# A change to a kernel

A Trainium2 kernel in Tile for eight cores. Each change is traced through the code before it is run; then its result is given, and at the end why.

## The inputs

From the reference program:

~~~python
kernel_name = 'mk_macaron_d1_jaxref_r8_c119d0'
~~~

The reference program's inputs, by name, type and shape, before any split over the cores:

~~~text
L0_attn_hidden_states: bfloat16 [4, 512, 256]
L0_attn_wq_a: bfloat16 [256, 64]
L0_attn_q_a_norm_w: bfloat16 [64]
L0_attn_wq_b: bfloat16 [64, 2048]
L0_attn_wkv_a: bfloat16 [256, 128]
L0_attn_kv_a_norm_w: bfloat16 [64]
L0_attn_wkv_b: bfloat16 [64, 2048]
L0_attn_wo: bfloat16 [1024, 256]
L0_ffn_gate_kernel: bfloat16 [256, 8]
L0_ffn_w0_kernel: bfloat16 [8, 256, 512]
L0_ffn_w1_kernel: bfloat16 [8, 256, 512]
L0_ffn_wo_kernel: bfloat16 [8, 512, 256]
~~~

## The kernel

This version passes the check below. Parts that the changes do not touch are left out, as marked.

~~~python
import contextlib
import functools
import math
import ml_dtypes
import numpy as np
import concourse.bass as bass
from concourse import mybir
from concourse.libnrt import (
    PhysicalAddress,
    get_dma_mask_from_physical,
    logical_to_physical_core_id,
)
P = 128
BF = mybir.dt.bfloat16
F32 = mybir.dt.float32
I32 = mybir.dt.int32
ACT = mybir.ActivationFunctionType
ALU = mybir.AluOpType
NE, EMB, MLP, NH, T = 8, 256, 512, 16, 256
NP = NH // 2
SCALE = 128 ** -0.5
KVW = 512 + 130
CAP = 64
CAP1 = 56
ALL = [list(range(8))]
EXPSET = "natural_log_exp_and_others"
def input_shard_spec():
    return {"L0_attn_hidden_states": (("core_a", "core_b"), "hbm", None)}
def _rope_tables():
    dim, seq, base, factor, orig = 64, 512, 10000.0, 40.0, 512
    def mscale(scale, m):
        return 1.0 if scale <= 1 else 0.1 * m * math.log(scale) + 1.0
# ... lines 33 to 35 left out
    def corr(n):
        return dim * math.log(orig / (n * 2 * math.pi)) / (2 * math.log(base))
# ... lines 38 to 49 left out
def _phys(logical, node):
    return logical_to_physical_core_id(logical, node, trn_type="TRN2")
def kernel(tc, ins, outs):
    nc = tc.nc
    V, S, G, PE, SP = nc.vector, nc.scalar, nc.gpsimd, nc.tensor, nc.sync
    ET = mybir.EngineType
# ... lines 56 to 81 left out
    ):
        peer = ap_.tile([P, KVW], BF, name="peer")
        gat = ap_.tile([P, 8, 2, EMB], BF, name="gat")
        dwarm = wp.tile([P, 512], BF, name="dwarm")
# ... lines 86 to 91 left out
        x_sb = ap_.tile([P, 2, EMB], BF, name="x_sb")
        cst = wp.tile([P, 320], BF, name="cst")
        idb, tri, iota = cst[:, 0:128], cst[:, 128:256], cst[:, 256:320]
        SP.dma_start(out=x_sb[:, 0, :], in_=x_in[0, 0:P])
        wg16 = wp.tile([P, 2, NE], BF, name="wg16")
        S.dma_start(out=x_sb[:, 1, :], in_=x_in[0, P:T])
        S.dma_start(out=cst[:], in_=cst_d[:, :])
        wgf = wp.tile([P, 2, 2, NE], F32, name="wgf")
        ones = wp.tile([P, P], BF, name="ones")
        idf = wp.tile([P, P], F32, name="idf")
        G.memset(ones[:], 1.0)
        w0 = [wp.tile([P, 2, MLP], BF, name=f"w0_{e}") for e in range(NE)]
        w1 = [wp.tile([P, 2, MLP], BF, name=f"w1_{e}") for e in range(NE)]
        wo = [wp.tile([P, 4, EMB], BF, name=f"wo_{e}") for e in range(NE)]
        def load_expert(e, out_proj=True):
            SP.dma_start(out=w0[e][:], in_=ins["L0_ffn_w0_kernel"][e].rearrange("(k p) m -> p k m", p=P))
            SP.dma_start(out=w1[e][:], in_=ins["L0_ffn_w1_kernel"][e].rearrange("(k p) m -> p k m", p=P))
            if out_proj:
                load_out(e)
        def load_out(e):
            SP.dma_start(out=wo[e][:], in_=ins["L0_ffn_wo_kernel"][e].rearrange("(k p) m -> p k m", p=P))
        wqn = wp.tile([64, NH, 64], BF, name="wqn")
        WA = wp.tile([P, 4, 4, 64], BF, name="WA")
        wkn = wp.tile([64, NH, 64], BF, name="wkn")
        wvn = wp.tile([64, NH, 64], BF, name="wvn")
        wao = wp.tile([P, NP, EMB], BF, name="wao")
        wa = wp.tile([P, 2, 192], BF, name="wa")
        wac = wp.tile([P, 2, 256], BF, name="wac")
        nw = wp.tile([P, 2], BF, name="nw")
        ktab = wp.tile([P, 2, 2, 64], F32, name="ktab")
        qtab = wp.tile([P, 3, T], F32, name="qtab")
# ... lines 123 to 147 left out
        mhalf = wp.tile([P, 2], F32, name="mhalf")
        eps5 = wp.tile([P, 1], F32, name="eps5")
        nmu = wp.tile([P, 2], F32, name="nmu")
        dum = wp.tile([P, 8], F32, name="dum")
        kc = wp.tile([P, 2], BF, name="kc")
# ... lines 153 to 156 left out
        def table(func, dep):
            S.activation(out=dum[0:1, 0:1], in_=dep, func=func)
        def rsqrt_pool(dst, var, eps):
            ve = wk.tile(list(var.shape), F32, name="ve")
            V.tensor_scalar(out=ve[:], in0=var, scalar1=eps, scalar2=None, op0=ALU.add)
            G.tensor_tensor(out=dst, in0=ve[:], in1=mhalf[:, 0:var.shape[1]], op=ALU.pow)
        def rsqrt_act(dst, var, eps):
            ln = wk.tile(list(var.shape), F32, name="lnv")
            S.activation(out=ln[:], in_=var, func=ACT.Ln, bias=eps[:])
            S.activation(out=dst, in_=ln[:], func=ACT.Exp, scale=-0.5)
        def warm(n, cols=512):
            t = ps.tile([P, 512], F32, name="h")
            for _ in range(n):
                PE.matmul(out=t[:, 0:cols], lhsT=dwarm[:, 0:128], rhs=dwarm[:, 0:cols], start=True, stop=True)
        def ln_stats(src):
            st = wk.tile([P, 6], F32, name="bnst")
            mv = wk.tile([P, 2], F32, name="mv")
            V.bn_stats(out=st[:], in_=src)
            V.bn_aggr(out=mv[:], in_=st[:])
            return mv
        fsl = ap_.tile([P, 2, T], BF, name="fsl")
        fit = ap_.tile([P, 4, T], BF, name="fit")
        fs = ap_.tile([P, 32], F32, name="fs")
        class Ffn:
            def __init__(self, src, tag, final):
                self.src, self.tag, self.final = src, tag, final
                self.acc = [src[:, t, :] for t in range(2)]
                def pair(shape, dt, name):
                    return [ap_.tile(shape, dt, name=f"{name}{tag}{t}") for t in range(2)]
                self.xTT = ap_.tile([P, 2, 2, P], BF, name="xT" + tag)
# ... lines 187 to 191 left out
                self.ohwT = pair([P, 4, P], BF, "ohwT")
                self.its, self.h1, self.ys, self.mv = {}, {}, {}, {}
                self.gt, self.xg, self.yp, self.th = {}, {}, {}, {}
                self.sx = None
                self.cap = CAP1 if tag == "a" else CAP
                self.itp = [ap_.tile([P, 4, P], BF, name=f"it{tag}{e}") if e else None for e in range(4 if tag == "a" else NE)]
                if tag == "a":
                    self.itp[0] = ap_.tile([P, 4, P], BF, name="ita0")
                    for it in self.itp:
                        G.memset(it[:].rearrange("p m (a c) -> p m a c", a=2)[:, :, :, CAP1:CAP], 0.0)
                self.yp[0] = [wk.tile([P, EMB], BF, name=f"yp{t}") for t in range(2)]
                for t in range(2):
                    G.memset(self.yp[0][t][64 * t:64 * t + 64], 0.0)
            def stats(self, t):
                mv = ln_stats(self.src[:, t, :])
                rstd = wk.tile([P, 2], F32, name="rstd")
                rsqrt_pool(rstd[:, 0:1], mv[:, 1:2], 1e-5)
                self.mv[t] = mv, rstd
            def rhalf(self, t):
                rstd = self.mv[t][1]
                G.tensor_scalar(out=rstd[:, 1:2], in0=rstd[:, 0:1], scalar1=-0.5, scalar2=None, op0=ALU.mult)
            def norm(self, t):
                mv, rstd = self.mv[t]
                V.tensor_scalar(out=self.xh[t][:], in0=self.src[:, t, :], scalar1=mv[:, 0:1], scalar2=rstd[:, 0:1],
                                op0=ALU.subtract, op1=ALU.mult)
            def flip(self, t, cp=None, big=False):
                pT = ps.tile([P, 2, P], BF, name="h") if big else pm.tile([P, 2, P], BF, name="m")
                for k in range(2):
                    PE.transpose(out=pT[:, k, :], in_=self.xh[t][:, k * P:(k + 1) * P], identity=idb)
                (cp or V.tensor_copy)(out=self.xT[t], in_=pT[:])
            def gate_t(self, t, cp):
                pT = pm.tile([P, 2, P], self.src.dtype, name="m")
                for k in range(2):
                    PE.transpose(out=pT[:, k, :], in_=self.src[:, t, k * P:(k + 1) * P], identity=idb if self.src.dtype == BF else idf[:])
                cp(out=self.gT[t][:], in_=pT[:])
            def gate_mm(self, t):
                lgp = self.gt[t] = pm.tile([P, NE], F32, name="m")
                for k in range(2):
                    PE.matmul(out=lgp[:], lhsT=self.gT[t][:, k, :], rhs=wgf[:, t, k, :], start=(k == 0), stop=(k == 1))
            def gate_a(self, t):
                m8 = wk.tile([P, 8], F32, name="m8")
                V.max(out=m8[:], in_=self.gt[t][:])
                self.gt[t] = self.gt[t], m8
            def gate_b(self, t, th=True):
                lg, m8 = self.gt[t]
                V.tensor_scalar(out=self.mkb[t][:], in0=lg[:], scalar1=m8[:, 1:2], scalar2=0.25, op0=ALU.is_ge, op1=ALU.mult)
                self.lgm = getattr(self, "lgm", {})
                lgs = wk.tile([P, NE], F32, name="lgs")
                V.tensor_copy(out=lgs[:], in_=lg[:])
                self.lgm[t] = lgs, m8
                if th:
                    self.gate_th(t)
            def gate_th(self, t):
                lg, m8 = self.lgm[t]
                rstd = self.mv[t][1]
                nb = wk.tile([P, 1], F32, name="nb")
                V.tensor_scalar(out=nb[:], in0=m8[:, 0:1], scalar1=m8[:, 1:2], scalar2=rstd[:, 1:2], op0=ALU.add, op1=ALU.mult)
                self.th[t] = wk.tile([P, NE], F32, name="th")
                S.activation(out=self.th[t][:], in_=lg[:], func=ACT.Tanh, bias=nb[:], scale=rstd[:, 0:1])
            def gate_p(self, t):
                pos = pm.tile([P, NE], F32, name="m")
                PE.matmul(out=pos[:], lhsT=tri, rhs=self.mkb[t][:], start=True, stop=True)
                self.gt[t] = pos
            def gate_c(self, t):
                pos = self.gt[t]
                pm_ = wk.tile([P, NE], BF, name="posm")
                V.scalar_tensor_tensor(out=pm_[:], in0=self.mkb[t][:], scalar=-128.0, in1=pos[:], op0=ALU.mult, op1=ALU.add)
                self.gt[t] = pm_
            def gate_w(self, t):
                V.scalar_tensor_tensor(out=self.cw[t][:], in0=self.th[t][:], scalar=1.0, in1=self.mkb[t][:], op0=ALU.add, op1=ALU.mult)
            def gate_d(self, t):
                V.tensor_tensor(out=self.oh[t][:], in0=iota.unsqueeze(1).to_broadcast([P, NE, CAP]),
                                in1=self.gt[t][:].unsqueeze(2).to_broadcast([P, NE, CAP]), op=ALU.is_equal)
            def gate_e(self, t):
                G.tensor_tensor(out=self.ohw[t][:], in0=self.oh[t][:],
                                in1=self.cw[t][:].unsqueeze(2).to_broadcast([P, NE, CAP]), op=ALU.mult)
            def flip_oh(self, t):
                pT = pm.tile([P, 4, P], BF, name="m")
                for p in range(4):
                    PE.transpose(out=pT[:, p, :], in_=self.ohw[t][:, 2 * p:2 * p + 2, :].rearrange("p a b -> p (a b)"), identity=idb)
                V.tensor_copy(out=self.ohwT[t][:], in_=pT[:])
            def _hid(self, key, e, rhs, mid=None):
                for w, wt in enumerate((w0[e], w1[e])):
                    hp = ps.tile([P, 4, P], F32, name="h")
# ... lines 276 to 278 left out
                                      start=(k == 0), stop=(k == 1))
                    if w == 0:
                        sl = self.sl = wk.tile([P, 4, P], BF, name="sl")
                        S.activation(out=sl[:], in_=hp[:], func=ACT.Silu)
                        if mid is not None:
                            mid()
                self.h1[key] = hp, sl
            def hid_part(self, hp, wt, t, ms):
                for m in ms:
                    for k in range(2):
                        PE.matmul(out=hp[:, m, :], lhsT=wt[:, k, m * P:(m + 1) * P], rhs=self.xT[t][:, k, :],
                                  start=(k == 0), stop=(k == 1))
            def hid(self, e, t, mid=None):
                self._hid((e, t), e, lambda k: self.xT[t][:, k, :], mid)
            def mul(self, *key):
                hp, sl = self.h1.pop(key)
                it = self.its[key] = wk.tile([P, 4, P], BF, name="it")
                V.tensor_tensor(out=it[:], in0=hp[:], in1=sl[:], op=ALU.mult)
            def proj(self, *key):
                it = self.its.pop(key)
                if key not in self.ys:
                    self.ys[key] = pm.tile([P, EMB], F32, name="m")
                y = self.ys[key]
                for m in range(4):
                    PE.matmul(out=y[:], lhsT=it[:, m, :], rhs=wo[key[0]][:, m, :], start=(m == 0), stop=(m == 3))
            def add(self, e, t):
                y = self.ys.pop((e, t))
                dst = wk.tile([P, EMB], F32, name="accs")
                col = e ^ t
                V.scalar_tensor_tensor(out=dst[:], in0=y[:], scalar=self.cw[t][:, col:col + 1], in1=self.acc[t],
                                       op0=ALU.mult, op1=ALU.add)
                self.acc[t] = dst[:]
            def gather(self, p):
                xg = pm.tile([P, 2, 2, P], F32, name="m")
                first = 1 if p == 0 else 0
                for t in range(2):
                    for k in range(2):
                        for i in range(first, 2):
                            off = (i ^ t) * CAP
                            PE.matmul(out=xg[:, i, k, off:off + CAP1], lhsT=self.xh[t][:, k * P:(k + 1) * P],
                                      rhs=self.oh[t][:, 2 * p + (i ^ t), 0:CAP1], start=True, stop=True)
                x = self.xg[p] = wk.tile([P, 2, 2, P], BF, name="xgs")
                v = [a[:].rearrange("p i k (h c) -> p (i k) h c", c=CAP)[:, 2 * first:4, :, 0:CAP1] for a in (x, xg)]
                S.copy(out=v[0], in_=v[1])
            def shid(self, e):
                p, i = e // 2, e % 2
                def cut(a):
                    return a.rearrange("p (h c) -> p h c", c=CAP)[:, :, 0:CAP1]
                for w, wt in enumerate((w0[e], w1[e])):
                    hp = ps.tile([P, 4, P], F32, name="h")
                    for m in range(4):
                        for k in range(2):
                            PE.matmul(out=cut(hp[:, m, :]), lhsT=wt[:, k, m * P:(m + 1) * P], rhs=cut(self.xg[p][:, i, k, :]),
                                      start=(k == 0), stop=(k == 1))
                    if w == 0:
                        sl = wk.tile([P, 4, P], BF, name="sl")
                        S.activation(out=self.cut4(sl), in_=self.cut4(hp), func=ACT.Silu)
                self.h1[e,] = hp, sl
            def cut4(self, a):
                return a[:].rearrange("p m (h c) -> p (m h) c", c=CAP)[:, :, 0:CAP1]
            def smul(self, e):
                hp, sl = self.h1.pop((e,))
                it = self.its[e,] = self.itp[e % 4]
                V.tensor_tensor(out=self.cut4(it), in0=self.cut4(hp), in1=self.cut4(sl), op=ALU.mult)
            def gatherh(self, p, t):
                xg = pm.tile([P, 2, 2, CAP], F32, name="m")
                first = 1 if p == 0 else 0
                for k in range(2):
                    for i in range(first, 2):
                        PE.matmul(out=xg[:, i, k, :], lhsT=self.xh[t][:, k * P:(k + 1) * P],
                                  rhs=self.oh[t][:, 2 * p + (i ^ t), :], start=True, stop=True)
                x = self.xg[p, t] = wk.tile([P, 2, 2, CAP], BF, name="xgh")
                S.copy(out=x[:, first:2], in_=xg[:, first:2])
            def flowh(self, e, t):
                p, i = e // 2, e % 2
                hp = ps.tile([P, 2, 4, CAP], F32, name="h")
                for w, wt in enumerate((w0[e], w1[e])):
                    for m in range(4):
                        for k in range(2):
                            PE.matmul(out=hp[:, w, m, :], lhsT=wt[:, k, m * P:(m + 1) * P], rhs=self.xg[p, t][:, i, k, :],
                                      start=(k == 0), stop=(k == 1))
                sl = wk.tile([P, 4, CAP], BF, name="slh")
                S.activation(out=sl[:], in_=hp[:, 0], func=ACT.Silu)
                self.h1[e, t, "h"] = hp, sl
            def mulh(self, e, t):
                hp, sl = self.h1.pop((e, t, "h"))
                if (e,) not in self.its:
                    self.its[e,] = self.itp[e]
                off = (e % 2 ^ t) * CAP
                V.tensor_tensor(out=self.its[e,][:, :, off:off + CAP], in0=hp[:, 1], in1=sl[:], op=ALU.mult)
            def yout(self, e, cps=None):
                p, i = e // 2, e % 2
                y = self.ys.pop((e,))
                if i == 0:
                    self.yp[p] = [wk.tile([P, EMB], BF, name=f"yp{t}") for t in range(2)]
                yp = self.yp[p]
                cp = S.copy if self.tag == "b" else V.tensor_copy
                c0, c1 = cps or (cp, cp)
                c0(out=yp[1 - i][64:128], in_=y[64:128])
                c1(out=yp[i][0:64], in_=y[0:64])
            def scatter(self, p, ts=(0, 1)):
                if p == 0:
                    self.sx = pm.tile([P, 2, EMB], F32, name="m")
                for t in ts:
                    PE.matmul(out=self.sx[:, t, :], lhsT=self.ohwT[t][:, p, :], rhs=self.yp[p][t][:],
                              start=(p == 0 and t == 0), stop=(p == 3), skip_group_check=True)
            def finish(self, t):
                V.tensor_tensor(out=self.final[:, t, :], in0=self.sx[:, t, :], in1=self.acc[t], op=ALU.add)
            def flag(self, bad=None):
                fl = pm.tile([1, 48], F32, name="m")
                n = 14
                for lo, t, c0, c1 in ((0, 0, 1, 8), (7, 1, 2, 8), (13, 1, 0, 1)):
                    PE.matmul(out=fl[:, lo:lo + c1 - c0], lhsT=kc[:, 0:1], rhs=self.mkb[t][:, c0:c1], start=True, stop=True)
                if bad is not None:
                    n = 46
                    PE.matmul(out=fl[:, 14:46], lhsT=kc[:, 1:2], rhs=bad, start=True, stop=True)
                fi = ap_.tile([1, 1], I32, name="flag" + self.tag)
                V.tensor_reduce(out=fi[:], in_=fl[:, 0:n], axis=mybir.AxisListType.X, op=ALU.max)
                return fi
            def dense(self, experts, clear, hp=None):
                hp = hp or [[ps.tile([P, 2, T], F32, name="h") for _ in range(2)] for _ in range(2)]
                for e in experts:
                    for w, wt in enumerate((w0[e], w1[e])):
                        for m in range(4):
                            for k in range(2):
                                PE.matmul(out=hp[m // 2][w][:, m % 2, :].rearrange("p (t c) -> p t c", t=2),
                                          lhsT=wt[:, k, m * P:(m + 1) * P], rhs=self.xTT[:, :, k, :], start=(k == 0), stop=(k == 1))
                    for j in range(2):
                        S.activation(out=fsl[:], in_=hp[j][0][:], func=ACT.Silu)
                        V.tensor_tensor(out=fit[:, 2 * j:2 * j + 2, :], in0=hp[j][1][:], in1=fsl[:], op=ALU.mult)
                    for t in range(2):
                        y = hp[t][0][:, 0, :]
                        for m in range(4):
                            PE.matmul(out=y, lhsT=fit[:, m, t * P:(t + 1) * P], rhs=wo[e][:, m, :], start=(m == 0), stop=(m == 3))
                        col = e ^ t
                        V.scalar_tensor_tensor(out=self.acc[t], in0=y, scalar=self.cw[t][:, col:col + 1], in1=self.acc[t],
                                               op0=ALU.mult, op1=ALU.add)
                if clear:
                    V.memset(self.sx[:], 0.0)
                    for t in range(2):
                        V.memset(self.ohwT[t][:], 0.0)
            def regate(self, t, tp, lgt):
                lg, gp = lgt[:, 0, 0:NE], lgt[:, 1, :].rearrange("p (k c) -> p k c", k=2)
                V.bn_stats(out=fs[:, 0:6], in_=self.src[:, t, :])
                V.bn_aggr(out=fs[:, 6:8], in_=fs[:, 0:6])
                S.activation(out=fs[:, 9:10], in_=fs[:, 7:8], func=ACT.Ln, bias=eps5[:])
                S.activation(out=fs[:, 8:9], in_=fs[:, 9:10], func=ACT.Exp, scale=-0.5)
                V.tensor_scalar(out=self.xh[t][:], in0=self.src[:, t, :], scalar1=fs[:, 6:7], scalar2=fs[:, 8:9], op0=ALU.subtract, op1=ALU.mult)
                for k in range(2):
                    PE.transpose(out=tp[:, k, :], in_=self.xh[t][:, k * P:(k + 1) * P], identity=idb)
                    PE.transpose(out=gp[:, k, :], in_=self.src[:, t, k * P:(k + 1) * P], identity=idf[:])
                V.tensor_copy(out=self.xT[t], in_=tp[:, 0:2, :])
                V.tensor_copy(out=self.gT[t][:], in_=gp)
                for k in range(2):
                    PE.matmul(out=lg, lhsT=self.gT[t][:, k, :], rhs=wgf[:, t, k, :], start=(k == 0), stop=(k == 1))
                V.max(out=fs[:, 10:18], in_=lg)
                V.tensor_scalar(out=self.mkb[t][:], in0=lg, scalar1=fs[:, 11:12], scalar2=0.25, op0=ALU.is_ge, op1=ALU.mult)
                V.tensor_scalar(out=fs[:, 0:1], in0=fs[:, 10:11], scalar1=fs[:, 11:12], scalar2=-0.5, op0=ALU.add, op1=ALU.mult)
                V.tensor_scalar(out=fs[:, 0:1], in0=fs[:, 0:1], scalar1=fs[:, 8:9], scalar2=None, op0=ALU.mult)
                S.activation(out=fs[:, 24:32], in_=lg, func=ACT.Tanh, bias=fs[:, 0:1], scale=fs[:, 8:9])
                V.scalar_tensor_tensor(out=self.cw[t][:], in0=fs[:, 24:32], scalar=1.0, in1=self.mkb[t][:], op0=ALU.add, op1=ALU.mult)
                V.tensor_copy(out=self.acc[t], in_=self.src[:, t, :])
            def sum_sx(self, t):
                dst = wk.tile([P, EMB], F32, name="accs")
                V.tensor_tensor(out=dst[:], in0=self.sx[:, t, :], in1=self.acc[t], op=ALU.add)
                self.acc[t] = dst[:]
            def add_fin(self, e, t):
                col = e ^ t
                V.scalar_tensor_tensor(out=self.final[:, t, :], in0=self.ys.pop((e, t))[:], scalar=self.cw[t][:, col:col + 1],
                                       in1=self.acc[t], op0=ALU.mult, op1=ALU.add)
            def sparse(self, hooks):
                def flow(e):
                    self.shid(e)
                    self.smul(e)
                def down(e):
                    self.proj(e)
                    self.yout(e)
                def hook(k):
                    for fn in hooks.get(k, ()):
                        fn()
                self.gather(1)
                flow(1)
                hook(1)
                flow(2)
                hook(2)
                down(1)
                flow(3)
                hook(3)
                self.gather(2)
                self.scatter(0)
                down(2)
                flow(4)
                hook(4)
                down(3)
                flow(5)
                hook(5)
                self.gather(3)
                self.scatter(1)
                down(4)
                flow(6)
                hook(6)
                down(5)
                flow(7)
                self.scatter(2)
                hook(7)
        qsc = wp.tile([P, 1], F32, name="qsc")
        ksc = wp.tile([P, 2], F32, name="ksc")
        vsc = wp.tile([P, 1], F32, name="vsc")
        WB = wp.tile([P, 4, 2, 64], BF, name="WB")
        WkBD = wp.tile([P, NP, 128], BF, name="WkBD")
        WvBD = wp.tile([P, NP, 128], BF, name="WvBD")
        WqT = wp.tile([P, NP, 64], BF, name="WqT")
        Wvo = wp.tile([P, NP, EMB], BF, name="Wvo")
        def prep_pool():
            G.memset(eps5[:], 1e-5)
            for t in range(2):
                G.tensor_scalar(out=nmu[:, t:t + 1], in0=f1.mv[t][0][:, 0:1], scalar1=-1.0, scalar2=None, op0=ALU.mult)
            G.memset(WkBD[:], 0.0)
            G.memset(WvBD[:], 0.0)
            G.memset(ksc[:], 1.0)
        def prep_sc():
            G.tensor_scalar(out=qsc[:], in0=nw[:, 0:1], scalar1=8.0 * SCALE, scalar2=None, op0=ALU.mult)
            G.tensor_scalar(out=vsc[:], in0=nw[:, 1:2], scalar1=8.0, scalar2=None, op0=ALU.mult)
            G.tensor_scalar(out=ksc[64:128, 0:1], in0=nw[64:128, 1:2], scalar1=8.0, scalar2=None, op0=ALU.mult)
            G.tensor_scalar(out=ksc[0:64, 1:2], in0=nw[0:64, 1:2], scalar1=8.0, scalar2=None, op0=ALU.mult)
        def sum_wa():
            ws = pm.tile([P, 192], F32, name="m")
            for k in range(2):
                PE.matmul(out=ws[:], lhsT=ones[:], rhs=wa[:, k, :], start=(k == 0), stop=(k == 1))
            return ws
        def prep_wa(ws):
            V.scalar_tensor_tensor(out=wac[:, :, 0:192], in0=ws[:].unsqueeze(1).to_broadcast([P, 2, 192]), scalar=-1.0 / EMB,
                                   in1=wa[:], op0=ALU.mult, op1=ALU.add)
            raw = wac[:, :, 128:192].rearrange("p k (j o) -> p k j o", o=2)
            rot = wac[:, :, 192:256].rearrange("p k (j o) -> p k j o", o=2)
            G.tensor_scalar(out=rot[:, :, :, 0], in0=raw[:, :, :, 1], scalar1=-1.0, scalar2=None, op0=ALU.mult)
            G.tensor_copy(out=rot[:, :, :, 1], in_=raw[:, :, :, 0])
        def prep_wb(h0, h1):
            for h in range(2):
                qpe = WA[:, h0:h1, 3 * h, :].rearrange("r g (j o) -> r g j o", o=2)
                wb = WB[:, h0:h1, h, :].rearrange("r g (j o) -> r g j o", o=2)
                G.tensor_scalar(out=wb[:, :, :, 0], in0=qpe[:, :, :, 1], scalar1=-1.0, scalar2=None, op0=ALU.mult)
                G.tensor_copy(out=wb[:, :, :, 1], in_=qpe[:, :, :, 0])
        def prep_flip(src):
            tq = pm.tile([P, NP, 64], BF, name="m") if src is wqn else ps.tile([P, NP, 64], BF, name="h")
            for q in range(NP):
                PE.transpose(out=tq[:, q, :], in_=src[:, 2 * q:2 * q + 2, :].rearrange("r h d -> r (h d)"), identity=idb[0:64, 0:64])
            return tq
        def prep_bd(tq, dst, swap, cps):
            cps[0](out=dst[0:64, :, swap:swap + 64], in_=tq[0:64])
            cps[1](out=dst[64:128, :, 64 - swap:128 - swap], in_=tq[64:128])
        wsp = {}
        def prep_ws(g, evac=True):
            mp = wsp[g] = ps.tile([64, 4, 128], F32, name="h")
            for q in range(4):
                PE.matmul(out=mp[:, q, :], lhsT=WqT[:, g * 4 + q, :], rhs=WkBD[:, g * 4 + q, :], start=True, stop=True)
            if evac:
                WSc(g)
        def WSc(g):
            mp = wsp[g][:].rearrange("r (a p) n -> r a p n", p=2)
            for p in range(2):
                S.copy(out=WA[64 * p:64 * p + 64, g * 2:g * 2 + 2, 1:3, :].rearrange("r g b c -> r g (b c)"), in_=mp[:, :, p, :])
        def prep_wvo(g, act):
            vp = ps.tile([P, 2, EMB], F32, name="h")
            for q in range(2):
                PE.matmul(out=vp[:, q, :], lhsT=WvBD[:, g * 2 + q, :], rhs=wao[:, g * 2 + q, :], start=True, stop=True)
            if act:
                S.activation(out=Wvo[:, g * 2:g * 2 + 2, :], in_=vp[:], func=ACT.Copy, scale=vsc[:])
            else:
                V.tensor_scalar(out=Wvo[:, g * 2:g * 2 + 2, :], in0=vp[:], scalar1=vsc[:], scalar2=None, op0=ALU.mult)
        table(ACT.Silu, dum[0:1, 1:2])
        x1 = ap_.tile([P, 2, EMB], F32, name="x1")
        f1 = Ffn(x_sb, "a", x1)
        warm(7)
        f1.stats(0)
        f1.stats(1)
        f1.rhalf(0)
        f1.rhalf(1)
        f1.gate_t(0, S.copy)
        f1.gate_t(1, S.copy)
        wsum = pm.tile([P, NE], F32, name="m")
        for k in range(2):
# ... lines 561 to 564 left out
        for o in range(2):
            V.tensor_copy(out=wgf[:, 1].rearrange("p k (a o) -> p k a o", o=2)[:, :, :, o],
                          in_=wgf[:, 0].rearrange("p k (a o) -> p k a o", o=2)[:, :, :, 1 - o])
        warm(1)
        f1.flip(0, S.copy)
        f1.norm(1)
        f1.gate_mm(0)
        f1.flip(1, S.copy)
        f1.gate_mm(1)
        f1.gate_a(0)
        f1.hid(0, 0, mid=lambda: (f1.gate_b(0), f1.gate_p(0)))
# ... lines 576 to 584 left out
        f1.gate_w(0)
        f1.gate_w(1)
        f1.gate_e(0)
        f1.gate_e(1)
        G.tensor_copy(out=idf[:], in_=idb)
        f1.gather(0)
        f1.mul(0, 1)
        fl1 = f1.flag()
        prep_pool()
        x2T = ap_.tile([P, 2, 2, P], BF, name="x2T")
        mine = ap_.tile([P, KVW], BF, name="mine")
        cm = mine[:, 512:642].rearrange("p (t c) -> p t c", t=2)
        keyT = mine[:, 0:512].rearrange("p (h k) -> p h k", h=2)
        qcp = ap_.tile([P, 2, 2, 64], BF, name="qcp")
        kcat = ap_.tile([P, 2, 192], BF, name="kcat")
        kAB = ap_.tile([P, 2, 2, 64], F32, name="kAB")
        qlT = ap_.tile([P, 2, P], BF, name="qlT")
        ssq = ap_.tile([P, 2, 2], F32, name="ssq")
        rst = ap_.tile([P, 2, 2], F32, name="rst")
        junk = ap_.tile([P, 2, 2, 64], F32, name="junk")
        xc = ap_.tile([P, 2, EMB], BF, name="xc")
        lats, latp, st2, lnv = {}, {}, {}, {}
        G.memset(cm[:, :, 64:65], 1.0)
        ve2 = ap_.tile([P, 2], F32, name="ve2")
        rs2 = ap_.tile([P, 2], F32, name="rs2")
        epq = ap_.tile([P, 2], F32, name="epq")
        def lat_aggr(t):
            mv = wk.tile([P, 2], F32, name="mv")
            V.bn_aggr(out=mv[:], in_=st2[t][:])
            V.tensor_scalar(out=ve2[:, t:t + 1], in0=mv[:, 1:2], scalar1=1e-5, scalar2=None, op0=ALU.add)
        def lat_rs():
            G.tensor_tensor(out=rs2[:], in0=ve2[:], in1=mhalf[:], op=ALU.pow)
            V.tensor_scalar(out=epq[:], in0=ve2[:], scalar1=64e-6, scalar2=None, op0=ALU.mult)
        def lat_center(t):
            S.activation(out=xc[:, t, :], in_=x1[:, t, :], func=ACT.Identity, bias=nmu[:, t:t + 1])
        def lat_stats(t):
            st2[t] = wk.tile([P, 6], F32, name="bnst")
            V.bn_stats(out=st2[t][:], in_=x1[:, t, :])
        def lat_flip(t, cp):
            pT = pm.tile([P, 2, P], BF, name="m")
            for k in range(2):
                PE.transpose(out=pT[:, k, :], in_=xc[:, t, k * P:(k + 1) * P], identity=idb)
            cp(out=x2T[:, t], in_=pT[:])
        def lat_mm(t):
            lq = lats[t] = pm.tile([P, P], F32, name="m")
            lp = latp[t] = ps.tile([P, 2, 64], F32, name="h")
            for k in range(2):
                PE.matmul(out=lq[:], lhsT=x2T[:, t, k, :], rhs=wac[:, k, 0:128], start=(k == 0), stop=(k == 1))
            for k in range(2):
                PE.matmul(out=lp[:].rearrange("p c d -> p (c d)"), lhsT=x2T[:, t, k, :], rhs=wac[:, k, 128:256], start=(k == 0), stop=(k == 1))
        def lat_sq(t):
            for i in range(2):
                S.activation(out=junk[:, t, i], in_=lats[t][:, i * 64:i * 64 + 64], func=ACT.Square, accum_out=ssq[:, t, i:i + 1])
        def lat_ln(t):
            lnv[t] = wk.tile([P, 2], F32, name="lnv")
            S.activation(out=lnv[t][:], in_=ssq[:, t, :], func=ACT.Ln, bias=epq[:, t:t + 1])
        def lat_exp(t):
            S.activation(out=rst[:, t, :], in_=lnv[t][:], func=ACT.Exp, scale=-0.5)
        def lat_pe(t):
            V.scalar_tensor_tensor(out=kAB[:, t], in0=latp[t][:], scalar=rs2[:, t:t + 1], in1=ktab[:, t], op0=ALU.mult, op1=ALU.mult)
        def lat_pa(t):
            V.tensor_tensor(out=kcat[:, t, :].rearrange("p (a d) -> p a d", d=64)[:, 0:3:2, :],
                            in0=kAB[:, t, 0:1, :].to_broadcast([P, 2, 64]), in1=kAB[:, t, 1:2, :].to_broadcast([P, 2, 64]), op=ALU.add)
        def lat_scale_q(t):
            V.tensor_scalar(out=qcp[:, t], in0=lats[t][:, 0:64].unsqueeze(1).to_broadcast([P, 2, 64]), scalar1=rst[:, t, 0:1], scalar2=None, op0=ALU.mult)
        def lat_scale_k(t):
            V.tensor_scalar(out=kcat[:, t, 64:128], in0=lats[t][:, 64:128], scalar1=rst[:, t, 1:2], scalar2=None, op0=ALU.mult)
        def lat_cm(t):
            G.tensor_copy(out=cm[:, t, 0:64], in_=kcat[:, t, 64:128])
        def lat_k(t, act):
            kT = pm.tile([P, 2, P], BF, name="m")
            PE.transpose(out=kT[:, 0, :], in_=kcat[:, t, 0:128], identity=idb)
            PE.transpose(out=kT[:, 1, :], in_=kcat[:, t, 64:192], identity=idb)
            for h in range(2):
                dst = keyT[:, h, t * P:(t + 1) * P]
                if act:
                    S.activation(out=dst, in_=kT[:, h, :], func=ACT.Copy, scale=ksc[:, h:h + 1])
                else:
                    V.tensor_scalar(out=dst, in0=kT[:, h, :], scalar1=ksc[:, h:h + 1], scalar2=None, op0=ALU.mult)
        def lat_q(t):
            qT = pm.tile([P, P], BF, name="m")
            PE.transpose(out=qT[:], in_=qcp[:, t].rearrange("p a d -> p (a d)"), identity=idb)
            S.activation(out=qlT[:, t, :], in_=qT[:], func=ACT.Copy, scale=qsc[:])
        def guard1():
            rv1 = nc.values_load(fl1[0:1, 0:1], engines=[ET.PE, ET.Activation, ET.DVE])
            for lo, hi in ((1, 5), (5, 8)):
                with tc.If(rv1 > CAP1, preferred_fallthrough_block=False):
                    f1.dense(range(lo, hi), hi == 8)
                    S.preload_act_table_set(EXPSET)
        fl = {}
        def flips(**kw):
            for k, w in kw.items():
                fl[k] = prep_flip(w)
        hooks1 = {
            1: [lambda: f1.proj(0, 0), lambda: f1.flip_oh(0), lambda: f1.proj(0, 1)],
            2: [lambda: f1.add(0, 0), lambda: f1.flip_oh(1)],
            3: [lambda: f1.add(0, 1)],
        }
        f1.sparse(hooks1)
        S.preload_act_table_set(EXPSET)
        f1.proj(6)
        wsm = sum_wa()
        f1.proj(7)
        f1.yout(6, (S.copy, S.copy))
        prep_wa(wsm)
        f1.yout(7, (S.copy, S.copy))
        flips(q=wqn)
        f1.scatter(3)
        guard1()
        S.copy(out=WqT[:], in_=fl["q"][:])
        f1.finish(0)
        f1.finish(1)
        lat_center(0)
        lat_center(1)
        flips(k=wkn)
        lat_stats(0)
        lat_stats(1)
        qt = ap_.tile([P, 2, 2, NP, P], BF, name="qt")
        ex = {}
        ctxT = [ap_.tile([P, NP, P], BF, name=f"ctxT{t}") for t in range(2)]
        rcs = ap_.tile([P, 8, 4], F32, name="rcs")
        rcl = ap_.tile([P, 32], F32, name="rcl")
        bad = ap_.tile([P, 32], BF, name="bad")
        x2 = ap_.tile([P, 2, EMB], F32, name="x2")
        ctxn = {}
        def qprep(u, add_eng):
            t, g = u // 4, u % 4
            rb = [pm.tile([P, 3, P], F32, name="m") for _ in range(2)]
            wa4 = WA[:, g].rearrange("r b c -> r (b c)")
            for i, w in enumerate((wa4[:, 0:128], wa4[:, 128:256], WB[:, g].rearrange("r h c -> r (h c)"))):
                for p in range(2):
                    lo = 64 * p
                    PE.matmul(out=rb[p][:, i, :], lhsT=w[lo:lo + 64], rhs=qlT[lo:lo + 64, t, :], start=True, stop=True)
            ts = slice(t * P, (t + 1) * P)
            tb = wk.tile([P, 2, P], BF, name="tb")
            for p in range(2):
                V.tensor_tensor(out=tb[:, p], in0=rb[p][:, 2, :], in1=qtab[:, 2, ts], op=ALU.mult)
                V.tensor_tensor(out=qt[:, t, :, 2 * g + p, :], in0=rb[p][:, 0:2, :], in1=qtab[:, 0:2, ts], op=ALU.mult)
            gs = slice(2 * g, 2 * g + 2)
            for h in range(2):
                hs = slice(64 * h, 64 * h + 64)
                add_eng.tensor_tensor(out=qt[hs, t, h, gs, :], in0=qt[hs, t, h, gs, :], in1=tb[hs], op=ALU.add)
        def score(u, s, kv):
            t, g = u // 4, u % 4
            x = ex[u, s] = wk.tile([P, 2, 2, 2, P], BF, name=f"ex{s}")
            for kt in range(2):
                sc = ps.tile([P, 2, 2, P], F32, name="h")
                for h in range(2):
                    PE.matmul(out=sc[:, h], lhsT=kv[:, h * T + kt * P:h * T + (kt + 1) * P],
                              rhs=qt[:, t, h, 2 * g:2 * g + 2, :], start=True, stop=True)
                S.activation(out=x[:, kt], in_=sc[:], func=ACT.Exp)
        def ctx(u):
            cx = pm.tile([P, 2, 2, 65], F32, name="m")
            for p in range(2):
                for h in range(2):
                    for j in range(4):
                        kv = (mine, peer)[j // 2]
                        PE.matmul(out=cx[:, p, h, :], lhsT=ex[u, j // 2][:, j % 2, h, p, :],
                                  rhs=kv[:, 512 + (j % 2) * 65:512 + (j % 2) * 65 + 65],
                                  start=(j == 0), stop=(j == 3))
            rc = rcs[:, u, :].rearrange("p (a b c) -> p a b c", a=2, b=2)
            V.reciprocal(out=rc, in_=cx[:, :, :, 64:65])
            cn = ctxn[u] = wk.tile([P, 2, 2, 64], BF, name="ctxn")
            V.tensor_tensor(out=cn[:], in0=cx[:, :, :, 0:64], in1=rc.to_broadcast([P, 2, 2, 64]), op=ALU.mult)
        def flipc(u, cp=V.tensor_copy, big=False):
            t, g = u // 4, u % 4
            cT = ps.tile([P, 2, P], BF, name="h") if big else pm.tile([P, 2, P], BF, name="m")
            for p in range(2):
                PE.transpose(out=cT[:, p, :], in_=ctxn[u][:, p].rearrange("p h d -> p (h d)"), identity=idb)
            cp(out=ctxT[t][:, 2 * g:2 * g + 2, :], in_=cT[:])
        aos = {}
        def wvo(t, g0, g1):
            if g0 == 0:
                aos[t] = ps.tile([P, EMB], F32, name="h") if t else pm.tile([P, EMB], F32, name="m")
            for q in range(2 * g0, 2 * g1):
                PE.matmul(out=aos[t][:], lhsT=ctxT[t][:, q, :], rhs=Wvo[:, q, :], start=(q == 0), stop=(q == NP - 1))
            if g1 == 4:
                V.tensor_tensor(out=x2[:, t, :], in0=aos[t][:], in1=x1[:, t, :], op=ALU.add)
        def exact_attention(sc, tp):
            fx = fsl[:].rearrange("p a (b c) -> p (a b) c", c=P)
            fxT = fit[:, 0:2, :].rearrange("p a (b c) -> p (a b) c", c=P)
            fc = ap_.tile([P, 2, 64], BF, name="fc")
            fm = ap_.tile([P, 2], F32, name="fm")
            for t in range(2):
                for q in range(NP):
                    for h in range(2):
                        for i, kv in enumerate((mine, peer)):
                            PE.matmul(out=sc[:, i, :], lhsT=qt[:, t, h, q, :], rhs=kv[:, h * T:(h + 1) * T], start=True, stop=True)
                        V.tensor_reduce(out=fm[:, 0:1], in_=sc[:], axis=mybir.AxisListType.XY, op=ALU.max)
                        V.tensor_scalar(out=fm[:, 0:1], in0=fm[:, 0:1], scalar1=-1.0, scalar2=None, op0=ALU.mult)
                        S.activation(out=fx, in_=sc[:].rearrange("p a b -> p (a b)").rearrange("p (j k) -> p j k", k=P),
                                     func=ACT.Exp, bias=fm[:, 0:1])
                        for j in range(4):
                            PE.transpose(out=tp[:, j, :], in_=fx[:, j, :], identity=idb)
                        V.tensor_copy(out=fxT, in_=tp[:])
                        for j in range(4):
                            c0 = 512 + (j % 2) * 65
                            PE.matmul(out=sc[:, 0, 0:65], lhsT=fxT[:, j, :], rhs=(mine, peer)[j // 2][:, c0:c0 + 65],
                                      start=(j == 0), stop=(j == 3))
                        V.reciprocal(out=fm[:, 1:2], in_=sc[:, 0, 64:65])
                        V.tensor_scalar(out=fc[:, h, :], in0=sc[:, 0, 0:64], scalar1=fm[:, 1:2], scalar2=None, op0=ALU.mult)
                    PE.transpose(out=tp[:, 0, :], in_=fc[:].rearrange("p h d -> p (h d)"), identity=idb)
                    V.tensor_copy(out=ctxT[t][:, q, :], in_=tp[:, 0, :])
                for q in range(NP):
                    PE.matmul(out=sc[:, 1, :], lhsT=ctxT[t][:, q, :], rhs=Wvo[:, q, :], start=(q == 0), stop=(q == NP - 1))
                V.tensor_tensor(out=x2[:, t, :], in0=sc[:, 1, :], in1=x1[:, t, :], op=ALU.add)
        lat_flip(0, S.copy)
        lat_aggr(0)
        lat_aggr(1)
        lat_rs()
        prep_wb(0, 1)
        lat_flip(1, V.tensor_copy)
        warm(2)
        prep_bd(fl["k"], WkBD, 0, (S.copy, V.tensor_copy))
        lat_mm(0)
        lat_mm(1)
        warm(1)
        prep_ws(0, False)
        prep_sc()
# ... lines 804 to 814 left out
        flips(v=wvn)
        warm(2)
        lat_scale_q(0)
        lat_scale_k(0)
# ... lines 819 to 822 left out
        qprep(0, V)
        prep_bd(fl["v"], WvBD, 0, (S.copy, S.copy))
        lat_k(1, True)
        prep_ws(1)
# ... lines 827 to 845 left out
        f2 = Ffn(x2, "b", fin)
        for u in range(1, 8):
            if u + 1 < 8:
                score(u + 1, 0, mine)
            if u == 1:
                lat_q(1)
            if u <= 3:
                prep_wvo(u, False)
            if u == 6:
                wvo(0, 3, 4)
                f2.stats(0)
                f2.rhalf(0)
            if u < 7:
                ctx(u - 1)
            score(u, 1, peer)
            if u == 7:
                table(ACT.Silu, ex[7, 1][0:1, 1, 0, 0, 0:1])
                f2.norm(0)
                ctx(6)
            if u + 3 < 8:
                qprep(u + 3, G)
            if u == 7:
                f2.gate_mm(0)
                f2.gate_a(0)
                f2.gate_b(0, False)
                ctx(7)
                wvo(1, 0, 1)
                flipc(5, S.copy, True)
                f2.flip(0, None, True)
                flipc(6, S.copy, True)
            elif u >= 2:
                flipc(u - 2)
            if u == 5:
                wvo(0, 0, 3)
            if u == 6:
                f2.gate_t(0, V.tensor_copy)
        f2.gate_p(0)
        f2.gate_c(0)
        wvo(1, 1, 2)
        flipc(7)
        f2.gate_d(0)
        f2.hid(0, 0, mid=lambda: (wvo(1, 2, 4), f2.gatherh(0, 0), f2.gatherh(1, 0)))
        f2.stats(1)
        f2.rhalf(1)
        f2.gate_t(1, S.copy)
        f2.flowh(1, 0)
        f2.mul(0, 0)
        f2.gate_mm(1)
        f2.gate_th(0)
        f2.gate_a(1)
        f2.gate_b(1, False)
        f2.flowh(2, 0)
        f2.mulh(1, 0)
        f2.gate_w(0)
        f2.gate_e(0)
        f2.gate_p(1)
        f2.gatherh(2, 0)
        f2.gate_c(1)
        f2.norm(1)
        f2.flowh(3, 0)
        f2.mulh(2, 0)
        f2.gate_d(1)
        f2.proj(0, 0)
        f2.gatherh(3, 0)
        f2.mulh(3, 0)
        f2.flowh(4, 0)
        f2.gatherh(0, 1)
        f2.gatherh(1, 1)
        f2.flowh(5, 0)
        f2.mulh(4, 0)
        f2.flowh(1, 1)
        f2.mulh(5, 0)
        f2.flip_oh(0)
        f2.flowh(6, 0)
        f2.mulh(1, 1)
        f2.gate_th(1)
        f2.gatherh(2, 1)
        f2.flowh(2, 1)
        f2.proj(1)
        f2.yout(1)
        f2.mulh(6, 0)
        f2.gate_w(1)
        f2.gate_e(1)
        f2.flowh(7, 0)
        f2.mulh(2, 1)
        f2.flip(1)
        f2.flowh(3, 1)
        f2.mulh(7, 0)
        f2.proj(2)
        f2.mulh(3, 1)
        f2.yout(2)
        f2.add(0, 0)
        rflat = rcs[:].rearrange("p a b -> p (a b)")
        G.tensor_scalar(out=rcl[:], in0=rflat, scalar1=1e-20, scalar2=1e20, op0=ALU.max, op1=ALU.min)
        V.tensor_tensor(out=bad[:], in0=rcl[:], in1=rflat, op=ALU.not_equal)
        f2.flip_oh(1)
        f2.flowh(4, 1)
        f2.proj(3)
        f2.mulh(4, 1)
        f2.yout(3)
        f2.gatherh(3, 1)
        f2.flowh(5, 1)
        fl2 = f2.flag(bad[:])
        f2.scatter(0)
        f2.proj(4)
        f2.mulh(5, 1)
        f2.yout(4)
        f2.flowh(6, 1)
        rv2 = nc.values_load(fl2[0:1, 0:1], engines=[ET.PE, ET.Activation, ET.DVE])
        f2.scatter(1)
        f2.proj(5)
        f2.mulh(6, 1)
        f2.yout(5)
        f2.flowh(7, 1)
        f2.proj(6)
        f2.mulh(7, 1)
        f2.scatter(2)
        f2.yout(6)
        hp0 = ps.tile([P, 4, P], F32, name="h")
        f2.hid_part(hp0, w0[0], 1, range(4))
        sl01 = wk.tile([P, 4, P], BF, name="sl")
        S.activation(out=sl01[:], in_=hp0[:], func=ACT.Silu)
        f2.proj(7)
        y7 = f2.ys[7,]
        f2.yout(7)
        hps = [ps.tile([P, 4, P], F32, name="h") for _ in range(2)]
        for k in range(2):
            f2.hid_part(hps[k], w1[0], 1, range(2 * k, 2 * k + 2))
        f2.scatter(3, (0,))
        y01 = f2.ys[0, 1] = y7
        it01 = wk.tile([P, 4, P], BF, name="it")
        accs = list(f2.acc)
        V.tensor_tensor(out=it01[:, 0:2], in0=hps[0][:, 0:2], in1=sl01[:, 0:2], op=ALU.mult)
        with tc.If(rv2 <= CAP, preferred_fallthrough_block=True) as ok:
            f2.finish(0)
            V.tensor_tensor(out=it01[:, 2:4], in0=hps[1][:, 2:4], in1=sl01[:, 2:4], op=ALU.mult)
            for m in range(4):
                if m == 2:
                    f2.scatter(3, (1,))
                PE.matmul(out=y01[:], lhsT=it01[:, m, :], rhs=wo[0][:, m, :], start=(m == 0), stop=(m == 3))
        with ok.Else():
            f2.acc = accs
            hp = [[ps.tile([P, 2, T], F32, name="h"), ps.tile([P, 2, T], F32, name="h")],
                  [ps.tile([P, 2, T], F32, name="h"), pm.tile([P, 2, T], F32, name="m")]]
            sc = hp[0][0]
            tp = pm.tile([P, 4, P], BF, name="m")
            exact_attention(sc, tp)
            f2.regate(0, tp, sc)
            f2.regate(1, tp, sc)
            f2.dense(range(NE), False, hp)
            V.tensor_copy(out=fin[:, 0, :], in_=f2.acc[0])
            V.memset(f2.sx[:, 1, :], 0.0)
            V.memset(y01[:], 0.0)
        f2.sum_sx(1)
        f2.add_fin(0, 1)
        for arm in tc.SwitchCoreId([ET.Pool], n=512):
            lg_ = arm.logical
            r = lg_ % 8
            if r == 0:
                n_in = 0
                for o in range(1, 8):
                    src = _phys(lg_ + o, arm.node_id_4)
                    n_in += get_dma_mask_from_physical(src, int(arm) % 128).bit_count()
                cc.wait_inc(rv_o0, n_in, acquire=[gat[:, :, 0, :]])
                cc.wait_inc(rv_o1, n_in, acquire=[gat[:, :, 1, :]])
                continue
            dst = _phys(lg_ - r, arm.node_id_4)
            pa = PhysicalAddress.from_phys(dst, node_id=arm.node_id_4)
            mask = get_dma_mask_from_physical(int(arm) % 128, dst)
            for t, sem in ((0, rv_o0), (1, rv_o1)):
                cc.remote_dma(gat[:, r, t, :], fin[:, t, :], remote_sem=sem, pid=pa.pnc, routing_id=arm.pa.rid, dma_engine_mask=mask)
        ov = out.rearrange("b (h t p) e -> p (b h) t e", h=2, p=P)
        SP.dma_start(out=ov[:, :, 0], in_=gat[:, :, 0, :])
        S.dma_start(out=ov[:, :, 1], in_=gat[:, :, 1, :])
~~~

## The check

Each version is built for the chip and then run in the instruction-level simulator with its race detector on. The run must end, and the outputs must be finite and agree with the reference within bounds. A version can fail by a data race, a semaphore race, a deadlock, NaN or inf, wrong values, a read of memory that it has not written, or a refusal by the build. The simulator fills memory that was never written with NaN and refuses most reads of bytes that still belong to an earlier tile. Tile gives a tile its slot at its first write; tiles of one tag take their slots in the order in which the code first writes them, while other ready work may be reordered; a deadlock over slots is found when the kernel is built.

## Change 1, to the kernel above

~~~diff
--- before.py
+++ after.py
@@ -377,7 +377,7 @@
                 c0(out=yp[1 - i][64:128], in_=y[64:128])
                 c1(out=yp[i][0:64], in_=y[0:64])
             def scatter(self, p, ts=(0, 1)):
-                if p == 0:
+                if p == 0 and 0 in ts:
                     self.sx = pm.tile([P, 2, EMB], F32, name="m")
                 for t in ts:
                     PE.matmul(out=self.sx[:, t, :], lhsT=self.ohwT[t][:, p, :], rhs=self.yp[p][t][:],
@@ -683,11 +683,12 @@
         f1.sparse(hooks1)
         S.preload_act_table_set(EXPSET)
         f1.proj(6)
+        f1.proj(7)
         wsm = sum_wa()
-        f1.proj(7)
         f1.yout(6, (S.copy, S.copy))
+        f1.yout(7, (S.copy, S.copy))
         prep_wa(wsm)
-        f1.yout(7, (S.copy, S.copy))
+        warm(4)
         flips(q=wqn)
         f1.scatter(3)
         guard1()
@@ -946,32 +947,34 @@
         f2.gatherh(3, 1)
         f2.flowh(5, 1)
         fl2 = f2.flag(bad[:])
-        f2.scatter(0)
+        f2.scatter(0, (0,))
         f2.proj(4)
         f2.mulh(5, 1)
         f2.yout(4)
         f2.flowh(6, 1)
         rv2 = nc.values_load(fl2[0:1, 0:1], engines=[ET.PE, ET.Activation, ET.DVE])
-        f2.scatter(1)
+        f2.scatter(1, (0,))
         f2.proj(5)
         f2.mulh(6, 1)
         f2.yout(5)
         f2.flowh(7, 1)
         f2.proj(6)
         f2.mulh(7, 1)
-        f2.scatter(2)
+        f2.scatter(2, (0,))
         f2.yout(6)
+        f2.proj(7)
+        y7 = f2.ys[7,]
+        f2.yout(7)
         hp0 = ps.tile([P, 4, P], F32, name="h")
         f2.hid_part(hp0, w0[0], 1, range(4))
         sl01 = wk.tile([P, 4, P], BF, name="sl")
         S.activation(out=sl01[:], in_=hp0[:], func=ACT.Silu)
-        f2.proj(7)
-        y7 = f2.ys[7,]
-        f2.yout(7)
         hps = [ps.tile([P, 4, P], F32, name="h") for _ in range(2)]
-        for k in range(2):
-            f2.hid_part(hps[k], w1[0], 1, range(2 * k, 2 * k + 2))
+        f2.hid_part(hps[0], w1[0], 1, range(2))
         f2.scatter(3, (0,))
+        for p in range(3):
+            f2.scatter(p, (1,))
+        f2.hid_part(hps[1], w1[0], 1, range(2, 4))
         y01 = f2.ys[0, 1] = y7
         it01 = wk.tile([P, 4, P], BF, name="it")
         accs = list(f2.acc)
~~~

### Trace

1. The hunks in order.
 - `scatter`: `self.sx` is made only when `p == 0 and 0 in ts`. This touches pool `pm`, tag "m".
 - f1 tail: `f1.proj(7)` moves before `sum_wa()`, `f1.yout(7, ...)` moves before `prep_wa(wsm)`, and `warm(4)` is added (pool `ps`, tag "h").
 - f2 tail: `scatter(0..2)` run with `(0,)` only. `proj(7)`, `y7` and `yout(7)` move before `hp0`. The two w1 `hid_part` calls are split around `scatter(3, (0,))` and three new `scatter(p, (1,))` calls. Tags touched are "m", "h", "yp0" and "yp1".

2. New condition. f1's `self.scatter(0)` uses the default `ts=(0, 1)`, so 0 is in `ts` and the tile is made. f2's `scatter(0, (0,))` makes the tile, and `scatter(0, (1,))` later keeps it, so both halves use one `sx`. This closes at `if p == 0 and 0 in ts`.

3. Does splitting t=0 from t=1 spoil the accumulation bits? `sx` is [P, 2, 256] F32, which is 2048 bytes: one bank, with t=0 in columns 0-255 and t=1 in 256-511.
 - `start=(p == 0 and t == 0)` is true only in the first matmul. The Trainium skill on PSUM says that such a matmul clears the bits of the whole 2 KiB bank on the quadrants written, and that one without the flag overwrites where the bit is clear and adds where it is set.
 - p=0,t=0 clears 512 columns and sets 0-255. p=1, 2, 3 with t=0 add to 0-255.
 - Then p=0,t=1 has start False and finds 256-511 clear, so it overwrites. p=1, 2 with t=1 add, and p=3,t=1 in the If adds with stop.
 - No second start falls in between, so both sums are complete and in the former p order. `skip_group_check=True` is still there for the interleaved stop.

4. Could p=0,t=1 be scheduled before p=0,t=0? The first write of the tile is the t=0 matmul. Its operands are `ohwT[0]` (from `flip_oh(0)`, early) and `yp[0][0]` (written whole by `yout(1)` and the memset). The t=1 matmul needs `ohwT[1]`, which comes from the later `flip_oh(1)`, and stands far later in the code. Moving t=1 among the t=0 matmuls of p=1..3 would be harmless, as only p=0,t=0 clears. Nothing printed suggests the swap that would hurt.

5. f1 tail, tag "m". Live are `sx`, y6, y7 and `ws`: four, and before the change `sx`, y6, `ws`, y7: the same four. In the passing kernel the Else uses `sx`, `y01`, a `pm` part of `hp`, and `tp`, so `pm` likely holds at least four slots. `yout(6)` and `yout(7)` do not need `wsm`, so y6 and y7 drain on S. `prep_wa` frees `ws`, and `flips(q=wqn)` takes a freed slot. No cycle arises.

6. `warm(4)`: its tile is 512 F32, one bank, written by TensorE with start and stop from `dwarm`, and nobody reads it. The "h" tiles before it (`shid(7)`'s two) drain by Silu and `smul(7)`, neither of which waits for the warm tile. `prep_flip(wqn)` uses `pm`, so the four "h" tiles of `guard1`'s `dense` still find their slots after the warm tile's release. `wac` is written by `prep_wa` before `lat_mm` reads it, as before.

7. Tags "yp0"/"yp1": does delaying t=1 hold too many slots? `yout` makes new pairs at e=2, 4, 6, and `yp[0]` is written by memset in `__init__`.
 - Before, `yp[p]` was fully read by `scatter(p)`: `yp[0]` was freed ahead of `yout(4)` and `yp[1]` ahead of `yout(6)`, so two slots were enough.
 - Now `yp[0][1]`, `yp[1][1]` and `yp[2][1]` stay live until after `scatter(3, (0,))`, while `yout(6)` writes `yp[3][1]`. That is four live of "yp1"; "yp0" still needs two.
 - The bufs of `wk` are in a left-out line, so the count cannot be read directly.

8. Does anything show the depth of `wk`? The tag "xgh" has, in code order, `gatherh(3, 0)`, `gatherh(0, 1)` and `gatherh(1, 1)`, all before `flowh(5, 0)`, which still reads `xg[2, 0]`. So (2,0), (3,0), (0,1) and (1,1) are live in code order: four. The tag "ex0" has three live, as `score(u + 1, 0, mine)` precedes `ctx(u - 1)`. Reordering could serve those with fewer slots, but they fit a depth of four or so.

9. With three slots, would `yp[3][1]` close a cycle? `yout(6)`'s c0 writes `yp[1][64:128]` and would wait, holding y6. `scatter(3, (0,))` needs only `yp[3][0]`, filled by c1 of `yout(6)` and c0 of `yout(7)`, separate copies, which helps only if a scheduler may issue them while c0 of `yout(6)` waits. "m" then holds `sx`, y6 and y7: three of four. In that case the t=1 scatters follow and free the slots. With two slots, y4, y5, y6 and `sx` fill four "m" slots before y7, a likely deadlock if t=1 must follow t=0. Nothing printed shows so shallow a pool, and steps 7-8 point away from it.

10. Moved `proj(7)` and `yout(7)`. `its[7]` is complete after `mulh(7, 0)` and `mulh(7, 1)`, both earlier. y7 takes an "m" slot, with y6 drained by `yout(6)` directly before. `y01 = y7` is rewritten by start=True matmuls in the If or a memset in the Else, after `yout(7)`'s reads, an order Tile tracks on the tile. `wo[7]` is loaded.

11. Moved `hid_part`. `hps[0]` gets m=0,1 and `hps[1]` gets m=2,3, the same as the old loop with k=0 and k=1. The readers `hps[0][:, 0:2]` and `hps[1][:, 2:4]` match. First writes in "h" remain `hp0`, `hps[0]`, `hps[1]`.

12. If and Else. In the If, `finish(0)` reads `sx[:, 0]` after all four t=0 matmuls, and `scatter(3, (1,))` writes the other half of that bank. Tile serialises two engines on one bank of a tensor, and this pair existed before. In the Else, `V.memset(f2.sx[:, 1, :], 0.0)` overwrites the three partial t=1 sums, so `sum_sx(1)` adds 0. Both arms leave `sx[:, 1]` written.

13. Weighing. The arithmetic of the bank holds, every operand has its writer earlier, and "m" and "h" need no more slots than before. The riskiest new access is the write of `yp[3][1]` in `yout(6)`, with three older "yp1" tiles unread. The evident four-deep use of `wk` in "xgh" supports it, though the bufs line is left out. The forecast is a pass, with a deadlock over "yp1" as the remaining risk.

Verdict before the run: it passes the check (chance of passing: 79 in 100).

### Result

The version passed the check.

## Why change 1 passed

A near version read memory that it had not written, or went out of bounds:

~~~text
concourse.bass_interp.WorkerFailure: Worker process crashed during simulation: 1 (exit code 1), 2 (exit code 1), 3 (exit code 1), 4 (exit code 1), 5 (exit code 1), 6 (exit code 1), 7 (exit code 1), 8 (exit code 1)
Worker 1 raised RuntimeError: Attempt to read data for psum tensor m_2652 (id: 192) accessed memory that's potentially conflicting with
- m_2589 (line 300, id: 185)
(The other workers' errors are in this exception's `raised`, and on stderr.)
~~~

From that version to this one:

~~~diff
--- before.py
+++ after.py
@@ -378,5 +378,5 @@
                 c1(out=yp[i][0:64], in_=y[0:64])
             def scatter(self, p, ts=(0, 1)):
-                if p == 0:
+                if p == 0 and 0 in ts:
                     self.sx = pm.tile([P, 2, EMB], F32, name="m")
                 for t in ts:
~~~

The delicate place is the second visit to pair 0. `scatter(0, (0,))` opens `sx`, `finish(0)` later reads `self.sx[:, 0, :]`, and between them the new loop calls `scatter(0, (1,))`. `if p == 0 and 0 in ts` makes no tile there, so both halves stay in one bank.

The rule is the Trainium skill's, on PSUM: a first matmul clears the written bits of the bank on its quadrants, and a later one overwrites where the bit is clear. The only start on `sx`, at p=0, t=0, leaves columns 256-511 clear, so p=0, t=1 overwrites and p=1 to 3 add.

The near version tested only `p == 0`. Its `scatter(0, (1,))` rebound `self.sx` to a fresh "m" tile in which only `[:, 1, :]` was ever written; the t=0 sums stayed in the old tile. The message names a read of `m_2652` whose bytes still belong to `m_2589`. Likely the read is `finish(0)`, and `m_2589` a projection tile from `self.ys[key] = pm.tile([P, EMB], F32, name="m")`, which the message's line 300 fits by count. The refusal follows the checker's rule on bytes of an earlier tile. The kernel before the change made one call with both halves, so `p == 0` alone sufficed there.

On a chip. No chip run of this version is shown, and a pass in the simulator leaves that open.

The trace in hindsight. The forecast was right. Step 2 decided it: `scatter(0, (1,))` "keeps it, so both halves use one `sx`", which is exactly what the near version lacked; step 3 supplied the bank arithmetic. Recounted: four "yp1" tiles live at `yout(6)`, four "xgh" tiles before `flowh(5, 0)`, and `sx`, y6, y7 and `ws` in "m". Steps 7 to 9 leaned on a guess, since the `bufs` of `wk` stand in a left-out line; the pass settles that this order builds without a slot deadlock, but not the number of slots. Step 4 closed on "Nothing printed suggests the swap that would hurt", a weak close; the result shows the built order gives right values. Which arm of the If ran is not printed, so the Else reading in step 12 is not confirmed.

To carry over. When a helper that creates its accumulator on the first index is called in separate parts, check that a later part does not create it again, and that every half read afterwards was written in the tile the name then holds.
